# Rework of the batch-0 q/k bias path, the q/k form layout, the prologue order and PSUM ring, and the closing of the last column group

A Trainium2 kernel in Tile, reviewed for correctness before it was run.

## The reference

~~~python
import numpy as np
import jax
import jax.numpy as jnp
def _softmax(x, axis=-1):
    return jax.nn.softmax(x, axis=axis)
def _gelu(x):
    return jax.nn.gelu(x, approximate=True)
def _silu(x):
    return jax.nn.silu(x)
def _sigmoid(x):
    return jax.nn.sigmoid(x)
def _layernorm(x, axis=-1, eps=1e-5):
    m = jnp.mean(x, axis=axis, keepdims=True)
    v = jnp.var(x, axis=axis, keepdims=True)
    return (x - m) / jnp.sqrt(v + eps)
def _scatter_add(tgt, idx, src, axis=0):
    return tgt.at[idx].add(src)
def _segment_sum(src, seg, n):
    return jax.ops.segment_sum(src, seg, n)
kernel_name = 'mk_conv_seq_d1_conv_nhwc256_79adce'
def setup_inputs(seed: int = 0):
    np.random.seed(seed)
    _w = jnp.asarray
    def _rec_inputs():
        import jax
        import jax.numpy as jnp
        _gk = jax.random.key(seed)
        x = -0.0002928 + 1 * jax.random.normal(jax.random.fold_in(_gk, 1), (4, 64, 64, 256), jnp.float32)
        return x
    x = _rec_inputs()
    def _L0_conv_setup():
        import jax, jax.numpy as jnp
        import numpy as np
        key = jax.random.key(seed)
        ks = jax.random.split(key, 8)
        B, W, H, C = (4, 64, 64, 256)
        C2 = C // 2
        s = 0.05
        x = jax.random.normal(ks[0], (B, W, H, C), dtype=jnp.float32)
        Wq = jax.random.normal(ks[1], (C, C2), dtype=jnp.float32) * s
        bq = jax.random.normal(ks[2], (C2,), dtype=jnp.float32) * s
        Wk = jax.random.normal(ks[3], (C, C2), dtype=jnp.float32) * s
        bk = jax.random.normal(ks[4], (C2,), dtype=jnp.float32) * s
        Wv = jax.random.normal(ks[5], (C, C), dtype=jnp.float32) * s
        bv = jax.random.normal(ks[6], (C,), dtype=jnp.float32) * s
        gamma = jnp.array([0.5], dtype=jnp.float32)
        return {'x': x, 'Wq': Wq, 'bq': bq, 'Wk': Wk, 'bk': bk, 'Wv': Wv, 'bv': bv, 'gamma': gamma}
    _L0_conv_all = _L0_conv_setup()
    _L0_conv_in = {k: v for k, v in _L0_conv_all.items() if k in ('Wq', 'bq', 'Wk', 'bk', 'Wv', 'bv', 'gamma', )}
    del _L0_conv_all
    return {
        "x": x,
        "L0_conv_Wq": _L0_conv_in["Wq"],
        "L0_conv_bq": _L0_conv_in["bq"],
        "L0_conv_Wk": _L0_conv_in["Wk"],
        "L0_conv_bk": _L0_conv_in["bk"],
        "L0_conv_Wv": _L0_conv_in["Wv"],
        "L0_conv_bv": _L0_conv_in["bv"],
        "L0_conv_gamma": _L0_conv_in["gamma"],
    }
def reference(x, L0_conv_Wq, L0_conv_bq, L0_conv_Wk, L0_conv_bk, L0_conv_Wv, L0_conv_bv, L0_conv_gamma):
    import jax
    import jax.numpy as jnp
    def _L0_conv_ref(x, Wq, bq, Wk, bk, Wv, bv, gamma):
        import jax, jax.numpy as jnp
        import numpy as np
        B, W, H, C = x.shape
        N = W * H
        q = jnp.einsum('bwhc,cd->bwhd', x, Wq) + bq
        k = jnp.einsum('bwhc,cd->bwhd', x, Wk) + bk
        v = jnp.einsum('bwhc,cd->bwhd', x, Wv) + bv
        pq = q.reshape(B, -1, N)
        pk = k.reshape(B, -1, N)
        pv = v.reshape(B, -1, N)
        energy = jnp.einsum('bcn,bcm->bnm', pq, pk)
        attention = jax.nn.softmax(energy, axis=-1)
        out = jnp.einsum('bcm,bnm->bcn', pv, attention)
        out = out.reshape(B, W, H, C)
        return gamma * out + x
    def _gn(v, G=32, eps=1e-5):
        B_, H_, W_, C_ = v.shape
        g = v.reshape(B_, H_, W_, G, C_ // G)
        m = jnp.mean(g, axis=(1, 2, 4), keepdims=True)
        s = jnp.var(g, axis=(1, 2, 4), keepdims=True)
        return ((g - m) / jnp.sqrt(s + eps)).reshape(v.shape)
    def _ln_c(v, eps=1e-6):
        m = jnp.mean(v, axis=-1, keepdims=True)
        s = jnp.var(v, axis=-1, keepdims=True)
        return (v - m) / jnp.sqrt(s + eps)
    def _ln_t(v, eps=1e-5):
        m = jnp.mean(v, axis=-1, keepdims=True)
        s = jnp.var(v, axis=-1, keepdims=True)
        return (v - m) / jnp.sqrt(s + eps)
    def _to_tokens(v):
        B_, H_, W_, C_ = v.shape
        return v.reshape(B_, H_ * W_, C_)
    def _from_tokens(t, like):
        return t.reshape(like.shape)
    x = _L0_conv_ref(x, L0_conv_Wq, L0_conv_bq, L0_conv_Wk, L0_conv_bk, L0_conv_Wv, L0_conv_bv, L0_conv_gamma)
    return x
~~~

## The kernel before

This version passed the check below.

~~~python
from contextlib import ExitStack
from itertools import cycle
import concourse.bass as bass
import concourse.tile as tile
from concourse import mybir
from concourse.masks import make_identity
from concourse._compat import with_exitstack
F32 = mybir.dt.float32
F32R = mybir.dt.float32r
I32 = mybir.dt.int32
AF = mybir.ActivationFunctionType
ALU = mybir.AluOpType
AX = mybir.AxisListType
PSUM = bass.MemoryType.PSUM
DRAM = bass.MemoryType.DRAM
@with_exitstack
def kernel_body(
    ctx: ExitStack,
    tc: tile.TileContext,
    x: bass.AP,
    wq: bass.AP,
    bq: bass.AP,
    wk: bass.AP,
    bk: bass.AP,
    wv: bass.AP,
    bv: bass.AP,
    gamma: bass.AP,
    out: bass.AP,
):
    nc = tc.nc
    B, W, H, C = x.shape
    P = 128
    N = W * H
    C2 = C // 2
    NM = N // P
    KC = C // P
    NI = NM // 2
    Z_LOW, Z_HIGH = 2.0**-60, 2.0**80
    assert (C, C2, N, KC) == (256, P, 4096, 2)
    def columns(t, nb):
        return t.rearrange("b w h c -> b (w h c)").rearrange(
            "b (a s g f) -> b g a s f", a=P, s=2, f=nb
        )
    XB = 256
    xv = columns(x, XB)
    const = ctx.enter_context(tc.tile_pool(name="const", bufs=1))
    E = 2.0**-12
    UPPER = 1.0 - 2.0**-13
    REST = 1.0 / (1.0 + E)
    NB = 512
    NJ = NB // P
    NG = N // NB
    NU = NM // 2
    STEPS = NG * NU
    LOOK = 2
    xg, og = columns(x, NB), columns(out, NB)
    ident = const.tile([P, P], F32, name="ident")
    ones_r = const.tile([P, P], F32R, name="ones")
    ones = ones_r.bitcast(F32)
    again = const.tile([P, 1], I32, name="again")
    gam3 = const.tile([P, 3], F32, name="gam")
    gam, gam1, gam2 = (gam3[:, i : i + 1] for i in range(3))
    zs = const.tile([P, 1], F32, name="zs")
    rall = const.tile([P, B * NG, NJ], F32, name="rall")
    bias = const.tile([P, 2 * C2], F32, name="bias")
    bvs = const.tile([P, KC], F32, name="bvs")
    with ExitStack() as fast:
        fast.enter_context(tc.manual_schedule())
        pool = lambda name, bufs, **kw: fast.enter_context(
            tc.tile_pool(name=name, bufs=bufs, **kw)
        )
        qkv = pool("qkv", 1)
        ppool = pool("ppool", 2)
        work = pool("work", 2)
        kpool = pool("kpool", 3)
        dram = pool("dram", 2, space=DRAM)
        ps_e = pool("ps_e", 2, space=PSUM)
        ps_p = pool("ps_p", 1, space=PSUM)
        ps_o = pool("ps_o", 1, space=PSUM)
        vall = qkv.tile([P, NU, 3, 2, C], F32R, tag="v", name="v")
        wf = qkv.tile([P, 2, 3, KC, C], F32R, tag="wf", name="wf")
        zd, rd = (dram.tile([B * NG, NB], F32, tag=n, name=n, bufs=1) for n in ("zd", "rd"))
        xs4 = work.tile([P, 4, 2, XB], F32, tag="o", name="xs", bufs=1)
        raw = ppool.tile([P, 2, KC, C], F32, tag="x", name="raw")
        scaled = ppool.tile([P, 2, KC, C], F32, tag="x", name="scaled")
        nc.sync.dma_start(xs4[:, 0], xv[0, 0])
        nc.scalar.dma_start(raw[:, 0, :, :C2], wq.rearrange("(k p) d -> p k d", p=P))
        nc.scalar.dma_start(raw[:, 0, :, C2:], wk.rearrange("(k p) d -> p k d", p=P))
        nc.sync.dma_start(raw[:, 1], wv.rearrange("(k p) e -> p k e", p=P))
        nc.gpsimd.memset(zs, 1.0)
        bf = work.tile([P, 3, KC, 2, P], F32R, tag="xf", name="bf", bufs=1)
        bf, bh = (bf[:, 0, k].rearrange("p s a -> p (s a)") for k in range(KC))
        rows = work.tile([P, 2, XB], F32, tag="xin", name="rows", bufs=1)[:33, 0]
        nc.scalar.dma_start(rows[:, :C2], bq.partition_broadcast(33))
        nc.scalar.dma_start(rows[:, C2:], bk.partition_broadcast(33))
        for eh in range(KC):
            nc.gpsimd.dma_start(bvs[:, eh : eh + 1], bv[eh * P : (eh + 1) * P].unsqueeze(1))
        make_identity(nc, ident)
        nc.vector.tensor_scalar(ones_r, zs.to_broadcast([P, P]), 1.0, None, ALU.mult)
        nc.scalar.activation(zs, zs, AF.Exp)
        wp = ps_e.tile([P, P], F32, tag="e", name="wp")
        for _ in range(6):
            nc.tensor.matmul(wp, ones, ones, start=True, stop=True)
        nc.gpsimd.dma_start(gam, gamma.partition_broadcast(P))
        nc.gpsimd.dma_start(bias[:, :C2], bq.partition_broadcast(P))
        nc.gpsimd.dma_start(bias[:, C2:], bk.partition_broadcast(P))
        qd, kf, vf, units, loads, now = {}, {}, {}, {}, {}, {}
        active, stores = [], []
        def proceed():
            for pieces in list(active):
                if next(pieces, StopIteration) is StopIteration:
                    active.remove(pieces)
        def split(h, l, d, y):
            nc.scalar.activation(h, y, AF.Identity, scale=UPPER * E)
            yield
            for t, f in ((d, 1.0 / E + 1.0), (l, 1.0 / E)):
                nc.vector.scalar_tensor_tensor(t, h.bitcast(F32), -f, y, ALU.mult, ALU.add)
                yield
        def weights(w):
            y, c = scaled[:, w], E ** -(w + 1)
            nc.vector.tensor_scalar(y, raw[:, w], c, None, ALU.mult)
            h, l, d = (wf[:, w, f] for f in range(3))
            nc.scalar.activation(h, raw[:, w], AF.Identity, scale=UPPER * E * c)
            yield
            for t, f in ((d, 1.0 / E + 1.0), (l, 1.0 / E)):
                nc.vector.scalar_tensor_tensor(t, h.bitcast(F32), -f, y, ALU.mult, ALU.add)
                yield
        def image(b):
            for g in range(NG):
                qd[b, g] = dram.tile([P, NJ, 3, P], F32R, tag=f"qd{g}", name=f"qd_{b}_{g}")
            for t in range(NU):
                kf[b, t] = dram.tile([P, 2, 3, P], F32R, tag=f"kf{t}", name=f"kf_{b}_{t}")
                vf[b, t] = dram.tile([P, 3, 2, C], F32R, tag=f"vf{t}", name=f"vf_{b}_{t}")
        def bank(name, shape, b, ring):
            if b:
                tile_ = spare(name, shape)
                now["turn"] += 1
                return tile_
            pool, tag = next(rings[ring])
            return pool.tile(shape, F32, tag=tag, name=name)
        def spare(name, shape):
            pool, tag = now["banks"][now["turn"] % len(now["banks"])]
            return pool.tile(shape, F32, tag=tag, name=name)
        def load_x(b, i):
            if i >= NI:
                return
            if b == 0:
                t = xs4[:, i % 4]
            else:
                t = work.tile([P, 2, XB], F32, tag="xin", name=f"x_{b}_{i}", bufs=1)
            if b or i:
                nc.sync.dma_start(t, xv[b, i])
            loads["x", b, i] = t
        def transposed(b, i):
            xs = loads.pop(("x", b, i))
            tp = units["xt", b, i] = bank(f"xt_{b}_{i}", [P, KC, 2, P], b, 0)
            for k in range(KC):
                for s in range(2):
                    nc.tensor.transpose(tp[:, k, s, :], xs[:, s, k * P : (k + 1) * P], ident)
        def x_forms(b, i):
            y = units.pop(("xt", b, i))
            if b == 0:
                f = ppool.tile([P, 3, KC, 2, P], F32R, tag="ld", name=f"xf_{b}_{i}")
            else:
                f = work.tile([P, 3, KC, 2, P], F32R, tag="xf", name=f"xf_{b}_{i}", bufs=1)
            units["xf", b, i] = f
            h = f[:, 0]
            nc.scalar.activation(h, y, AF.Identity, scale=UPPER)
            yield
            nc.vector.scalar_tensor_tensor(f[:, 2], h.bitcast(F32), 1.0 + E, y, ALU.mult, ALU.subtract)
            yield
            nc.vector.tensor_tensor(f[:, 1], y, h.bitcast(F32), ALU.subtract)
            yield
        def products(b, i, w, fs):
            xf = units["xf", b, i]
            if fs[0] == 2:
                units[w, b, i] = bank(f"qv{w}_{b}_{i}", [P, 2, C], b, 1)
            to = units[w, b, i]
            for s in range(2):
                for f in fs:
                    for k in range(KC):
                        if w:
                            left, right = wf[:, 1, f, k, s * P : (s + 1) * P], xf[:, f, k]
                        else:
                            left, right = xf[:, f, k, s, :], wf[:, 0, f, k]
                        nc.tensor.matmul(
                            to[:, s, :],
                            left,
                            right.rearrange("p s a -> p (s a)") if w else right,
                            start=(f == 2 and s == k == 0),
                            stop=(f == 1 and k == KC - 1),
                            skip_group_check=True,
                        )
        def biased(i):
            to = units[0, 0, i]
            for s in range(2):
                nc.tensor.matmul(
                    to[:, s, :], ones_r, bf, start=False, stop=False,
                    skip_group_check=True,
                )
        def seed_qk(b, i):
            y = units[0, b, i]
            if b == 0:
                nc.scalar.activation(y, y, AF.Identity, scale=REST)
                return
            nc.vector.scalar_tensor_tensor(
                y, y, REST, bias.unsqueeze(1).to_broadcast([P, 2, C]), ALU.mult, ALU.add
            )
        def seed_v(b, i):
            y = units[1, b, i]
            for eh in range(KC):
                nc.scalar.activation(
                    y[:, eh, :], y[:, eh, :], AF.Identity, bias=bvs[:, eh : eh + 1], scale=REST
                )
        def qk_forms(b, i):
            y = units.pop((0, b, i))
            if b == 0 and i % 3 == 2:
                f = f3
            else:
                f = work.tile([P, 2, 3, C], F32R, tag="pf", name=f"f_{b}_{i}")
            h = f[:, :, 0, :]
            nc.scalar.activation(h, y, AF.Identity, scale=UPPER / 64)
            yield
            for j, s, op in ((1, -64.0, ALU.add), (2, 64.0 * (1.0 + E), ALU.subtract)):
                nc.vector.scalar_tensor_tensor(f[:, :, j, :], h.bitcast(F32), s, y, ALU.mult, op)
                yield
            for s in range(2):
                stores.append((kf[b, i // 2 + NU // 2 * s][:, i % 2], f[:, s, :, C2:]))
                stores.append((qd[b, i // NJ + NG // 2 * s][:, i % NJ], f[:, s, :, :C2]))
        def v_forms(b, i):
            y = units.pop((1, b, i))
            units.pop(("xf", b, i))
            if b == 0:
                f = vall[:, i]
            else:
                f = work.tile([P, 3, 2, C], F32R, tag="pf", name=f"vf_{b}_{i}")
            yield from split(f[:, 0], f[:, 1], f[:, 2], y)
            if b:
                stores.append((vf[b, i], f))
        def store():
            for to, f in stores:
                nc.gpsimd.dma_start(to, f)
            stores.clear()
        def load_v(b, t):
            nc.gpsimd.dma_start(vall[:, t], vf[b, t])
        def load_q(b, g):
            t = work.tile([P, NJ, 3, P], F32R, tag="q", name=f"q_{b}_{g}")
            nc.gpsimd.dma_start(t, qd[b, g])
            loads["q", b, g] = t
        def load_k(n):
            b, u = divmod(n, STEPS)
            if b < B:
                t = kpool.tile([P, 2, 3, P], F32R, tag="k", name=f"k_{b}_{u}")
                nc.gpsimd.dma_start(t, kf[b, u % NU])
                loads["k", n] = t
        def forms(n, i, f):
            b, u = divmod(n, STEPS)
            return loads["k", n][:, i, f, :], loads["q", b, u // NU][:, :, f, :]
        def cross(n):
            if n >= B * STEPS:
                return
            for i in range(2):
                e = units["e", n, i] = ps_e.tile([P, NB], F32, tag="e", name=f"e_{n}_{i}")
                nc.tensor.matmul(e, *forms(n, i, 2), start=True, stop=False, skip_group_check=True)
                nc.scalar.mul(e, e, -REST)
        def energy(n):
            if n >= B * STEPS:
                return
            if n % NU:
                x = ppool.tile([P, 2, NB], F32, tag="x", name=f"x_{n}")
            else:
                x = ppool.tile([P, 2, NB], F32, tag="s", name=f"s_{n // NU}")
            units[n] = x
            for i in range(2):
                e = units.pop(("e", n, i))
                for f in range(2):
                    nc.tensor.matmul(
                        e, *forms(n, i, f), start=False, stop=(f == 1), skip_group_check=True
                    )
                nc.scalar.activation(x[:, i, :], e, AF.Exp, scale=(1.0 + E) ** 3 / E)
        def upper(n):
            if n >= B * STEPS:
                return
            h = ppool.tile([P, 2, NB], F32R, tag="h", name=f"h_{n}", bufs=3)
            nc.scalar.activation(h, units[n], AF.Identity, scale=UPPER)
            units[n] = units[n], h
        def halves(n):
            if n >= B * STEPS:
                return
            x, h = units[n]
            if n % NU:
                s = now["s"]
                nc.vector.tensor_tensor(s, s, x, ALU.add)
            else:
                now["s"] = x
            def whole():
                nc.vector.tensor_tensor(s[:, 0, :], s[:, 0, :], s[:, 1, :], ALU.add)
                now["sum"] = s
            if n == B * STEPS - 1:
                whole()
            ld = ppool.tile([P, 2, 2, NB], F32R, tag="ld", name=f"ld_{n}")
            l, d = ld[:, 0], ld[:, 1]
            nc.vector.tensor_tensor(l, x, h.bitcast(F32), ALU.subtract)
            nc.vector.scalar_tensor_tensor(
                d, h.bitcast(F32), 1.0 + E, x, ALU.mult, ALU.subtract
            )
            if n % NU == NU - 1 and n < B * STEPS - 1:
                whole()
            units[n] = h, l, d
        def attend(n, j, order=(0, 1, 2)):
            t = n % NU
            if t == 0:
                for i, c in enumerate("ab"):
                    pool, tag = ps_o, f"{c}{j}"
                    if j and n >= (B - 1) * STEPS and n // NU % 2 == 0:
                        pool, tag = now["banks"][i]
                    now[c, j] = pool.tile([P, NB], F32, tag=tag, name=f"{c}{j}_{n // NU}")
            for f in order:
                to = now["ab"[f == 2], j]
                for i in range(2):
                    nc.tensor.matmul(
                        to,
                        vall[:, t, f, i, j * P : (j + 1) * P],
                        units[n][f][:, i, :],
                        start=(t == 0 and i == 0 and f != 1),
                        stop=(t == NU - 1 and i == 1 and f != 0),
                        skip_group_check=True,
                    )
        def emptied(n, j, banks=None):
            if j == 0:
                now["o"] = work.tile([P, 2, 2, NB], F32, tag="o", name=f"o_{n // NU}", bufs=1)
            for c, scale in enumerate((gam2, gam1)):
                nc.scalar.activation(
                    now["o"][:, c, j, :],
                    banks[c] if banks else now["ab"[c], j],
                    AF.Identity,
                    scale=scale,
                )
        def sum_forms(n):
            s = now["total"] = now["sum"]
            f = work.tile([P, 2, NB], F32R, tag="r", name=f"zf_{n // NU}", bufs=1)
            h, l = now["z"] = f[:, 0, :], f[:, 1, :]
            nc.scalar.activation(h, s[:, 0, :], AF.Identity, scale=UPPER)
            yield
            nc.vector.tensor_tensor(l, s[:, 0, :], h.bitcast(F32), ALU.subtract)
            yield
        def sums(n):
            if n + NU < (B - 1) * STEPS:
                zp = spare(f"z_{n // NU}", [P, NB])
            else:
                pool, tag = (ps_o, "b1") if n // NU % 2 else now["banks"][1]
                zp = pool.tile([P, NB], F32, tag=tag, name=f"z_{n // NU}")
            for f, x in enumerate(now["z"]):
                nc.tensor.matmul(zp, ones_r, x, start=(f == 0), stop=(f == 1))
            nc.scalar.copy(now["total"][0:1, 0, :], zp[0:1, :])
        def finish(n, o, s):
            b, g = divmod(n, NG)
            r4 = rall[:, n, :]
            row = lambda t: t[n : n + 1, :]
            spread = lambda t: row(t).rearrange("o (p j) -> (o p) j", j=NJ)
            nc.sync.dma_start(row(zd), s[0:1, 0, :])
            yield
            nc.sync.dma_start(r4, spread(zd))
            yield
            yield
            nc.vector.reciprocal(r4, r4)
            yield
            nc.sync.dma_start(spread(rd), r4)
            nc.vector.tensor_tensor(o[:, 0], o[:, 0], o[:, 1], ALU.add)
            yield
            r = work.tile([P, NB], F32, tag="r", name=f"r_{n}", bufs=1)
            nc.sync.dma_start(r, rd[n, :].partition_broadcast(P))
            yield
            yield
            nc.vector.tensor_tensor(
                o[:, 0], o[:, 0], r.unsqueeze(1).to_broadcast([P, 2, NB]), ALU.mult
            )
            yield
            nc.gpsimd.dma_start(o[:, 0], xg[b, g], accum_op=ALU.add)
            yield
            yield
            yield
            nc.sync.dma_start(og[b, g], o[:, 0])
        def inside(ok, r):
            nc.vector.tensor_scalar(ok, r, 1.0 / Z_HIGH, None, ALU.is_ge)
            nc.vector.scalar_tensor_tensor(ok, r, 1.0 / Z_LOW, ok, ALU.is_le, ALU.mult)
        def finish_last(n, xr):
            b, g = B - 1, NG - 1
            S = now["sum"][:, 0, :]
            f = work.tile([P, 2, NB], F32R, tag="r", name="zf_last", bufs=1)
            nc.scalar.activation(f[:, 0, :], S, AF.Identity, scale=UPPER)
            nc.vector.tensor_tensor(f[:, 1, :], S, f[:, 0, :].bitcast(F32), ALU.subtract)
            attend(n, 0)
            attend(n, 1, (2,))
            zp = ps_e.tile([P, NJ, 2], F32, tag="e", name="zp")
            for j in range(NJ):
                for i in range(2):
                    nc.tensor.matmul(
                        zp[:, j, :], f[:, i, j::NJ], ones_r[:, :2], start=(i == 0), stop=(i == 1)
                    )
            emptied(n, 0)
            o = now["o"]
            work_ = ppool.tile([P, 2, NB], F32, tag="x", name="last")
            r, ok = work_[:, 0], work_[:, 1, : B * NG * NJ]
            r4 = rall[:, B * NG - 1, :]
            nc.vector.reciprocal(r4, zp[:, :, 0])
            inside(ok, rall.rearrange("p n j -> p (n j)"))
            nc.vector.tensor_reduce(zs, ok, AX.X, ALU.min)
            nc.vector.tensor_tensor(o[:, 0, 0, :], o[:, 0, 0, :], o[:, 1, 0, :], ALU.add)
            attend(n, 1, (0,))
            rp = ps_e.tile([P, NJ, P], F32, tag="e", name="rp")
            for j in range(NJ):
                nc.tensor.matmul(
                    rp[:, j, :], r4[:, j : j + 1].to_broadcast([P, P]), ident, start=True, stop=True
                )
            np_ = ps_p.tile([P, 1], F32, tag="p0", name="np")
            nc.tensor.matmul(np_, ones, zs, start=True, stop=True)
            attend(n, 1, (1,))
            nc.scalar.copy(r.rearrange("p (q j) -> p q j", j=NJ), rp.rearrange("p j q -> p q j"))
            nc.scalar.activation(o[:, 1, 1, :], now["b", 1], AF.Identity, scale=gam1)
            nc.gpsimd.tensor_tensor(o[:, 0, 0, :], o[:, 0, 0, :], r, ALU.mult)
            nc.gpsimd.tensor_tensor(xr[:, 0, :], xr[:, 0, :], o[:, 0, 0, :], ALU.add)
            nc.sync.dma_start(og[b, g][:, 0], xr[:, 0, :])
            nc.vector.tensor_scalar(again, np_, P - 0.5, None, ALU.is_lt)
            y = o[:, 1, 1, :]
            nc.vector.scalar_tensor_tensor(y, now["a", 1], gam2, y, ALU.mult, ALU.add)
            nc.vector.tensor_tensor(y, y, r, ALU.mult)
            nc.vector.tensor_tensor(xr[:, 1, :], xr[:, 1, :], y, ALU.add)
            nc.sync.dma_start(og[b, g][:, 1], xr[:, 1, :])
        R = STEPS // NI
        def step(n, engine):
            if n < 0:
                return
            b, u = divmod(n, STEPS)
            i, r = divmod(u, R)
            b += 1
            made = now["made"]
            if engine == "pe" and b < B:
                if r == 0:
                    transposed(b, i)
                elif r == 3:
                    products(b, i, 0, (2,))
                elif r == 4:
                    products(b, i, 0, (0, 1))
                elif r == 5:
                    products(b, i, 1, (2,))
                elif r == 6:
                    products(b, i, 1, (0, 1))
            elif engine == "act" and b < B:
                if r == 1:
                    made["x"] = x_forms(b, i)
                    next(made["x"])
                    load_x(b, i + 1)
                elif r == 5:
                    made["qk"] = qk_forms(b, i)
                    next(made["qk"])
                elif r == 6:
                    seed_v(b, i)
                elif r == 7:
                    made["v"] = v_forms(b, i)
                    next(made["v"])
            elif engine == "dve":
                if r == 0 and "v" in made:
                    for _ in made.pop("v"):
                        pass
                if b < B:
                    if r in (1, 2):
                        next(made["x"])
                    elif r == 3:
                        seed_qk(b, i)
                    elif r == 5:
                        next(made["qk"])
                    elif r == 6:
                        for _ in made.pop("qk"):
                            pass
                    elif r == 7:
                        next(made["v"])
        now["made"] = {}
        now["turn"], now["banks"] = 0, [(ps_p, "p0"), (ps_p, "p1")]
        rings = cycle(now["banks"]), cycle([(ps_o, tag) for tag in ("a0", "a1", "b0", "b1")])
        image(0)
        f3 = work.tile([P, 2, 3, C], F32R, tag="q", name="f3")
        for i in range(4):
            load_x(0, i)
        nc.vector.tensor_scalar(bf, zs.to_broadcast([P, C]), 0.0, None, ALU.mult)
        transposed(0, 0)
        w0, w1, x0 = weights(0), weights(1), x_forms(0, 0)
        next(w0)
        next(x0)
        nc.scalar.activation(bh[:33], rows, AF.Identity, scale=UPPER)
        next(w0)
        next(x0)
        nc.gpsimd.tensor_copy(bf[:1], bh[:1].bitcast(F32))
        nc.gpsimd.tensor_tensor(bf[32:33], rows[32:], bh[32:33].bitcast(F32), ALU.subtract)
        nc.gpsimd.tensor_scalar(bvs, bvs, REST / E, None, ALU.mult)
        next(x0)
        next(w0)
        products(0, 0, 0, (2,))
        biased(0)
        seed_qk(0, 0)
        transposed(0, 1)
        next(w1)
        x1 = x_forms(0, 1)
        next(x1)
        next(w1)
        next(w1)
        for _ in x1:
            pass
        nc.gpsimd.tensor_scalar(bias, bias, REST, None, ALU.mult)
        nc.gpsimd.tensor_scalar(gam1, gam, 1.0 + E, None, ALU.mult)
        nc.gpsimd.tensor_scalar(gam2, gam1, 1.0 + E, None, ALU.mult)
        for i in range(NI):
            products(0, i, 0, (0, 1))
            qk = qk_forms(0, i)
            next(qk)
            if i == 0:
                products(0, 0, 1, (2,))
                seed_v(0, 0)
            products(0, i, 1, (0, 1))
            vs = v_forms(0, i)
            next(vs)
            xs = iter(())
            if i + 1 < NI:
                products(0, i + 1, 0, (2,))
                biased(i + 1)
                seed_qk(0, i + 1)
                products(0, i + 1, 1, (2,))
                seed_v(0, i + 1)
            if i + 2 < NI:
                transposed(0, i + 2)
                xs = x_forms(0, i + 2)
                next(xs)
            load_x(0, i + 4)
            for pieces in (qk, vs, xs):
                for _ in pieces:
                    pass
            store()
            if i in (7, 10):
                cross(i // 9)
            elif i in (8, 11):
                energy(i // 9)
            elif i in (9, 12):
                upper(i // 10)
            elif i == 14:
                halves(0)
            if i == 4:
                load_q(0, 0)
            if i in (4, 5, 6):
                load_k(i - 4)
            elif i in (8, 11):
                load_k(3 + i // 9)
        for n in range(B * STEPS):
            b, u = divmod(n, STEPS)
            g, t = divmod(u, NU)
            final = n == B * STEPS - 1
            if n == 0:
                image(1)
                load_x(1, 0)
            if u == STEPS - 5 and b + 2 < B:
                image(b + 2)
                load_x(b + 2, 0)
            if n == B * STEPS - 6:
                xr = ppool.tile([P, 2, NB], F32, tag="s", name="xr")
                nc.sync.dma_start(xr, xg[b, g])
            cross(n + LOOK)
            turn = t == NU - 1 and not final
            if t == 0 and n:
                upper(n + LOOK - 1)
            if turn:
                zf = sum_forms(n)
                next(zf)
            p = n - 4 if n < 16 else 2 * n - 20 if n < 24 else n + 4
            step(p, "act")
            if not final:
                attend(n, 0)
            energy(n + LOOK)
            load_k(n + LOOK + 3)
            store()
            late = n >= (B - 1) * STEPS
            if t == 0 and n:
                done = full
            if t == late and n > 1:
                emptied(n - 1 - late, 1, done)
            if turn:
                emptied(n, 0)
            else:
                upper(n + LOOK)
            step(p, "pe")
            if t == 2 * late and n > 2:
                sums(n - 1 - 2 * late)
                active.append(finish(n // NU - 1, now["o"], now["total"]))
            halves(n + 1)
            if turn:
                next(zf)
            step(p, "dve")
            if final:
                finish_last(n, xr)
                break
            attend(n, 1)
            full = now["a", 1], now["b", 1]
            if 16 <= n < 24:
                for engine in ("act", "pe", "dve"):
                    step(p + 1, engine)
            if t == 6 and n + NU < B * STEPS:
                load_q(*divmod(n // NU + 1, NG))
            if n >= STEPS - NU + 3 and (n - 3) // NU % NG == NG - 1 and (n - 3) // STEPS + 1 < B:
                load_v((n - 3) // STEPS + 1, (n - 3) % NU)
            proceed()
    NB = 512
    NG = N // NB
    NJ = NB // P
    NP = NM // 2
    with tc.If(nc.values_load(again[0:1, 0:1]) > 0), ExitStack() as general:
        pool = lambda name, bufs, **kw: general.enter_context(
            tc.tile_pool(name=name, bufs=bufs, **kw)
        )
        xpool, xtpool, qkv = pool("gx", 2), pool("gxt", 2), pool("gqkv", 1)
        ppool, work = pool("gp", NP + 2), pool("gw", 1)
        wqk_sb = qkv.tile([P, KC, 2 * C2], F32, tag="wqk", name="wqk_sb")
        nc.sync.dma_start(wqk_sb[:, :, :C2], wq.rearrange("(k p) d -> p k d", p=P))
        nc.sync.dma_start(wqk_sb[:, :, C2:], wk.rearrange("(k p) d -> p k d", p=P))
        wv_sb = qkv.tile([P, KC, C], F32, tag="wv", name="wv_sb")
        nc.sync.dma_start(wv_sb, wv.rearrange("(k p) e -> p k e", p=P))
        bqk_sb = qkv.tile([P, 2 * C2], F32, tag="bqk", name="bqk_sb")
        nc.gpsimd.dma_start(bqk_sb[:, :C2], bq.partition_broadcast(P))
        nc.gpsimd.dma_start(bqk_sb[:, C2:], bk.partition_broadcast(P))
        bv_sb = qkv.tile([P, KC], F32, tag="bv", name="bv_sb")
        for eh in range(KC):
            nc.gpsimd.dma_start(bv_sb[:, eh : eh + 1], bv[eh * P : (eh + 1) * P].unsqueeze(1))
        ps_s = pool("gs", 2, space=PSUM)
        ps_t = pool("gt", 2, space=PSUM)
        ps_o = pool("go", 1, space=PSUM)
        class Projection:
            def __init__(self, b, xpool, psum, xt_out, qk_out, v_out):
                self.b, self.xpool, self.psum = b, xpool, psum
                self.xt_out, self.qk_out, self.v_out = xt_out, qk_out, v_out
                self.xs, self.xt = {}, {}
            def load(self, g):
                if g < NI and g not in self.xs:
                    self.xs[g] = self.xpool.tile([P, 2, XB], F32, tag="x", name=f"x_{self.b}_{g}")
                    nc.sync.dma_start(self.xs[g], xv[self.b, g])
            def transposed(self, i):
                for g in range(i, i + 2):
                    self.load(g)
                pool, tag = self.psum()
                tp = pool.tile([P, KC, 2, P], F32, tag=tag, name=f"xt_{self.b}_{i}")
                for k in range(KC):
                    for s in range(2):
                        nc.tensor.transpose(
                            tp[:, k, s, :],
                            self.xs[i][:, s, k * P : (k + 1) * P],
                            ident,
                        )
                self.xt[i] = self.xt_out(i)
                nc.scalar.copy(self.xt[i], tp)
            def qk(self, i):
                pool, tag = self.psum()
                qk = pool.tile([P, 2, 2 * C2], F32, tag=tag, name=f"qk_{self.b}_{i}")
                for s in range(2):
                    for k in range(KC):
                        nc.tensor.matmul(
                            qk[:, s, :],
                            self.xt[i][:, k, s, :],
                            wqk_sb[:, k, :],
                            start=(k == 0),
                            stop=(k == KC - 1),
                        )
                for dst, o in self.qk_out(i):
                    w = dst.shape[2]
                    nc.vector.tensor_tensor(
                        dst,
                        qk[:, :, o : o + w],
                        bqk_sb[:, o : o + w].unsqueeze(1).to_broadcast([P, 2, w]),
                        ALU.add,
                    )
            def v(self, i):
                pool, tag = self.psum()
                vp = pool.tile([P, KC, C], F32, tag=tag, name=f"v_{self.b}_{i}")
                for eh in range(KC):
                    for k in range(KC):
                        nc.tensor.matmul(
                            vp[:, eh, :],
                            wv_sb[:, k, eh * P : (eh + 1) * P],
                            self.xt[i][:, k].rearrange("p s a -> p (s a)"),
                            start=(k == 0),
                            stop=(k == KC - 1),
                        )
                to, bias, scale = self.v_out(i)
                for eh in range(KC):
                    nc.scalar.activation(
                        to[:, eh, :],
                        vp[:, eh, :],
                        AF.Identity,
                        bias=bias[:, eh : eh + 1],
                        scale=scale,
                    )
        for b in range(B):
            pvT = qkv.tile([P, NM, C], F32, tag="pvT", name=f"gpvT_{b}")
            pq = qkv.tile([P, NM, P], F32, tag="pq", name=f"gpq_{b}")
            pk = qkv.tile([P, NM, P], F32, tag="pk", name=f"gpk_{b}")
            pqf = pq.rearrange("p j d -> p (j d)")
            pr = Projection(
                b,
                xpool,
                lambda: (ps_t, "t"),
                lambda i: xtpool.tile([P, KC, 2, P], F32, tag="xt", name=f"gxt_{b}_{i}"),
                lambda i: ((pq[:, i::NI, :], 0), (pk[:, i::NI, :], C2)),
                lambda i: (pvT[:, 2 * i : 2 * i + 2, :], bv_sb, 1.0),
            )
            for i in range(NI):
                pr.transposed(i)
                pr.qk(i)
                pr.v(i)
            for g in range(NG):
                ps = []
                mx = work.tile([P, 2, NB], F32, tag="mx", name=f"gmx_{b}_{g}")
                for t in range(NP):
                    sp = ps_s.tile([P, 2, NB], F32, tag="s", name=f"gs_{b}_{g}_{t}")
                    for h in range(2):
                        nc.tensor.matmul(
                            sp[:, h, :],
                            pk[:, 2 * t + h, :],
                            pqf[:, g * NB : (g + 1) * NB],
                            start=True,
                            stop=True,
                        )
                    p = ppool.tile([P, 2, NB], F32, tag="p", name=f"gp_{b}_{g}_{t}")
                    nc.scalar.copy(p, sp)
                    ps.append(p)
                    nc.vector.tensor_tensor(mx, mx if t else p, p, ALU.max)
                m1 = work.tile([P, NB], F32, tag="m1", name=f"gm1_{b}_{g}")
                nc.vector.tensor_tensor(m1, mx[:, 0, :], mx[:, 1, :], ALU.max)
                tp = ps_t.tile([P, NJ, P], F32, tag="t", name=f"gmt_{b}_{g}")
                for j in range(NJ):
                    nc.tensor.transpose(tp[:, j, :], m1[:, j * P : (j + 1) * P], ident)
                cm = work.tile([P, NJ], F32, tag="cm", name=f"gcm_{b}_{g}")
                nc.vector.tensor_reduce(cm, tp, AX.X, ALU.max)
                diag = work.tile([P, NJ, P], F32, tag="diag", name=f"gdiag_{b}_{g}")
                nc.vector.tensor_tensor(
                    diag,
                    ident.unsqueeze(1).to_broadcast([P, NJ, P]),
                    cm.unsqueeze(2).to_broadcast([P, NJ, P]),
                    ALU.mult,
                )
                sb = ps_t.tile([P, NB], F32, tag="t", name=f"gsb_{b}_{g}")
                nc.tensor.matmul(
                    sb, ones, diag.rearrange("p j n -> p (j n)"), start=True, stop=True
                )
                shift = work.tile([P, NB], F32, tag="shift", name=f"gshift_{b}_{g}")
                nc.vector.tensor_copy(shift, sb)
                ssum = work.tile([P, 2, NB], F32, tag="ssum", name=f"gssum_{b}_{g}")
                acc = [
                    ps_o.tile([P, NB], F32, tag=f"o{s}", name=f"go{s}_{b}_{g}")
                    for s in range(2)
                ]
                for t, p in enumerate(ps):
                    nc.vector.tensor_tensor(
                        p, p, shift.unsqueeze(1).to_broadcast([P, 2, NB]), ALU.subtract
                    )
                    nc.scalar.activation(p, p, AF.Exp)
                    if t == 0:
                        nc.vector.tensor_copy(ssum, p)
                    else:
                        nc.vector.tensor_tensor(ssum, ssum, p, ALU.add)
                    for h in range(2):
                        for s in range(2):
                            nc.tensor.matmul(
                                acc[s],
                                pvT[:, 2 * t + h, s * P : (s + 1) * P],
                                p[:, h, :],
                                start=(t == h == 0),
                                stop=(2 * t + h == NM - 1),
                            )
                xr = xpool.tile([P, 2, NB], F32, tag="xr", name=f"gxr_{b}_{g}")
                nc.sync.dma_start(xr, xg[b, g])
                nc.vector.tensor_tensor(ssum[:, 0, :], ssum[:, 0, :], ssum[:, 1, :], ALU.add)
                zb = ps_t.tile([P, NB], F32, tag="t", name=f"gzb_{b}_{g}")
                nc.tensor.matmul(zb, ones, ssum[:, 0, :], start=True, stop=True)
                r = work.tile([P, NB], F32, tag="r", name=f"gr_{b}_{g}")
                nc.vector.reciprocal(r, zb)
                for s in range(2):
                    y = work.tile([P, NB], F32, tag="y", name=f"gy_{b}_{g}_{s}")
                    nc.vector.scalar_tensor_tensor(y, r, gam, acc[s], ALU.mult, ALU.mult)
                    nc.vector.tensor_tensor(xr[:, s, :], xr[:, s, :], y, ALU.add)
                nc.sync.dma_start(og[b, g], xr)
_INS = [
    "x", "L0_conv_Wq", "L0_conv_bq", "L0_conv_Wk", "L0_conv_bk",
    "L0_conv_Wv", "L0_conv_bv", "L0_conv_gamma",
]
_OUT = (4, 64, 64, 256)
def kernel(**inputs):
    import numpy as _np
    import concourse.bacc as _bacc
    from concourse.bass_utils import run_bass_kernel_spmd as _run
    nc = _bacc.Bacc("TRN2", target_bir_lowering=False, num_devices=1)
    arrays, args = {}, []
    for name in _INS:
        a = _np.ascontiguousarray(inputs[name])
        arrays[f"in_{name}_dram"] = a
        args.append(
            nc.dram_tensor(
                f"in_{name}_dram", a.shape, mybir.dt.from_np(a.dtype), kind="ExternalInput"
            ).ap()
        )
    args.append(nc.dram_tensor("out_0_dram", _OUT, F32, kind="ExternalOutput").ap())
    with tile.TileContext(nc) as tc:
        kernel_body(tc, *args)
    r = _run(nc, [arrays], core_ids=[0])
    return r.results[0]["out_0_dram"]
~~~

## The change

The revision shortens the prologue and tail of the fast attention path. The batch-0 q/k bias becomes an operand already scaled by `REST`, whose matmul closes the accumulation group after the `(0, 1)` products instead of delaying the seed. The q/k forms are laid out as `[P, 2, 2, 3, P]`, so each store to DRAM moves one contiguous run per partition, and the PSUM ring order frees `a0`/`b0` first for the first attention step. The last group computes its reciprocals in plain column order, so the broadcast row is used straight from PSUM.

~~~diff
--- before.py
+++ after.py
@@ -88,17 +88,18 @@
         nc.scalar.dma_start(raw[:, 0, :, C2:], wk.rearrange("(k p) d -> p k d", p=P))
         nc.sync.dma_start(raw[:, 1], wv.rearrange("(k p) e -> p k e", p=P))
         nc.gpsimd.memset(zs, 1.0)
         bf = work.tile([P, 3, KC, 2, P], F32R, tag="xf", name="bf", bufs=1)
-        bf, bh = (bf[:, 0, k].rearrange("p s a -> p (s a)") for k in range(KC))
+        bf = bf[:, 0, 0].rearrange("p s a -> p (s a)")
         rows = work.tile([P, 2, XB], F32, tag="xin", name="rows", bufs=1)[:33, 0]
-        nc.scalar.dma_start(rows[:, :C2], bq.partition_broadcast(33))
-        nc.scalar.dma_start(rows[:, C2:], bk.partition_broadcast(33))
+        nc.vector.memset(rows, 0.0)
         for eh in range(KC):
             nc.gpsimd.dma_start(bvs[:, eh : eh + 1], bv[eh * P : (eh + 1) * P].unsqueeze(1))
         make_identity(nc, ident)
         nc.vector.tensor_scalar(ones_r, zs.to_broadcast([P, P]), 1.0, None, ALU.mult)
         nc.scalar.activation(zs, zs, AF.Exp)
+        nc.scalar.dma_start(rows[::32, :C2], bq.partition_broadcast(2))
+        nc.scalar.dma_start(rows[::32, C2:], bk.partition_broadcast(2))
         wp = ps_e.tile([P, P], F32, tag="e", name="wp")
         for _ in range(6):
             nc.tensor.matmul(wp, ones, ones, start=True, stop=True)
         nc.gpsimd.dma_start(gam, gamma.partition_broadcast(P))
@@ -187,17 +188,16 @@
                             to[:, s, :],
                             left,
                             right.rearrange("p s a -> p (s a)") if w else right,
                             start=(f == 2 and s == k == 0),
-                            stop=(f == 1 and k == KC - 1),
+                            stop=(f == 1 and k == KC - 1 and (b > 0 or w == 1)),
                             skip_group_check=True,
                         )
         def biased(i):
             to = units[0, 0, i]
             for s in range(2):
                 nc.tensor.matmul(
-                    to[:, s, :], ones_r, bf, start=False, stop=False,
-                    skip_group_check=True,
+                    to[:, s, :], ones_r, bf, start=False, stop=True, skip_group_check=True,
                 )
         def seed_qk(b, i):
             y = units[0, b, i]
             if b == 0:
@@ -212,22 +212,24 @@
                 nc.scalar.activation(
                     y[:, eh, :], y[:, eh, :], AF.Identity, bias=bvs[:, eh : eh + 1], scale=REST
                 )
         def qk_forms(b, i):
-            y = units.pop((0, b, i))
+            y = units.pop((0, b, i)).rearrange("p s (w a) -> p s w a", w=2)
             if b == 0 and i % 3 == 2:
                 f = f3
             else:
-                f = work.tile([P, 2, 3, C], F32R, tag="pf", name=f"f_{b}_{i}")
-            h = f[:, :, 0, :]
+                f = work.tile([P, 2, 2, 3, P], F32R, tag="pf", name=f"f_{b}_{i}")
+            h = f[:, :, :, 0, :]
             nc.scalar.activation(h, y, AF.Identity, scale=UPPER / 64)
             yield
             for j, s, op in ((1, -64.0, ALU.add), (2, 64.0 * (1.0 + E), ALU.subtract)):
-                nc.vector.scalar_tensor_tensor(f[:, :, j, :], h.bitcast(F32), s, y, ALU.mult, op)
+                nc.vector.scalar_tensor_tensor(
+                    f[:, :, :, j, :], h.bitcast(F32), s, y, ALU.mult, op
+                )
                 yield
             for s in range(2):
-                stores.append((kf[b, i // 2 + NU // 2 * s][:, i % 2], f[:, s, :, C2:]))
-                stores.append((qd[b, i // NJ + NG // 2 * s][:, i % NJ], f[:, s, :, :C2]))
+                stores.append((kf[b, i // 2 + NU // 2 * s][:, i % 2], f[:, s, 1]))
+                stores.append((qd[b, i // NJ + NG // 2 * s][:, i % NJ], f[:, s, 0]))
         def v_forms(b, i):
             y = units.pop((1, b, i))
             units.pop(("xf", b, i))
             if b == 0:
@@ -287,24 +289,29 @@
         def halves(n):
             if n >= B * STEPS:
                 return
             x, h = units[n]
-            if n % NU:
-                s = now["s"]
-                nc.vector.tensor_tensor(s, s, x, ALU.add)
-            else:
-                now["s"] = x
+            def summed():
+                if n % NU:
+                    s = now["s"]
+                    nc.vector.tensor_tensor(s, s, x, ALU.add)
+                else:
+                    now["s"] = x
             def whole():
+                s = now["sum"] = now["s"]
                 nc.vector.tensor_tensor(s[:, 0, :], s[:, 0, :], s[:, 1, :], ALU.add)
-                now["sum"] = s
+            if n not in (1, 2):
+                summed()
             if n == B * STEPS - 1:
                 whole()
             ld = ppool.tile([P, 2, 2, NB], F32R, tag="ld", name=f"ld_{n}")
             l, d = ld[:, 0], ld[:, 1]
             nc.vector.tensor_tensor(l, x, h.bitcast(F32), ALU.subtract)
             nc.vector.scalar_tensor_tensor(
                 d, h.bitcast(F32), 1.0 + E, x, ALU.mult, ALU.subtract
             )
+            if n in (1, 2):
+                summed()
             if n % NU == NU - 1 and n < B * STEPS - 1:
                 whole()
             units[n] = h, l, d
         def attend(n, j, order=(0, 1, 2)):
@@ -395,38 +402,44 @@
             zp = ps_e.tile([P, NJ, 2], F32, tag="e", name="zp")
             for j in range(NJ):
                 for i in range(2):
                     nc.tensor.matmul(
-                        zp[:, j, :], f[:, i, j::NJ], ones_r[:, :2], start=(i == 0), stop=(i == 1)
+                        zp[:, j, :],
+                        f[:, i, j * P : (j + 1) * P],
+                        ones_r[:, :2],
+                        start=(i == 0),
+                        stop=(i == 1),
                     )
-            emptied(n, 0)
-            o = now["o"]
-            work_ = ppool.tile([P, 2, NB], F32, tag="x", name="last")
-            r, ok = work_[:, 0], work_[:, 1, : B * NG * NJ]
+            attend(n, 1, (0,))
+            o = work.tile([P, 2, NB], F32, tag="o", name="o_last", bufs=1)
+            y0, y1 = o[:, 0, :], o[:, 1, :]
+            nc.scalar.activation(y0, now["a", 0], AF.Identity, scale=gam2)
+            nc.scalar.activation(y1, now["b", 1], AF.Identity, scale=gam1)
+            nc.vector.scalar_tensor_tensor(y0, now["b", 0], gam1, y0, ALU.mult, ALU.add)
+            ok = ppool.tile([P, 2, NB], F32, tag="x", name="last")[:, 0, : B * NG * NJ]
             r4 = rall[:, B * NG - 1, :]
             nc.vector.reciprocal(r4, zp[:, :, 0])
             inside(ok, rall.rearrange("p n j -> p (n j)"))
             nc.vector.tensor_reduce(zs, ok, AX.X, ALU.min)
-            nc.vector.tensor_tensor(o[:, 0, 0, :], o[:, 0, 0, :], o[:, 1, 0, :], ALU.add)
-            attend(n, 1, (0,))
-            rp = ps_e.tile([P, NJ, P], F32, tag="e", name="rp")
+            rp = ps_e.tile([P, NB], F32, tag="e", name="rp")
             for j in range(NJ):
                 nc.tensor.matmul(
-                    rp[:, j, :], r4[:, j : j + 1].to_broadcast([P, P]), ident, start=True, stop=True
+                    rp[:, j * P : (j + 1) * P],
+                    r4[:, j : j + 1].to_broadcast([P, P]),
+                    ident,
+                    start=True,
+                    stop=True,
                 )
             np_ = ps_p.tile([P, 1], F32, tag="p0", name="np")
             nc.tensor.matmul(np_, ones, zs, start=True, stop=True)
             attend(n, 1, (1,))
-            nc.scalar.copy(r.rearrange("p (q j) -> p q j", j=NJ), rp.rearrange("p j q -> p q j"))
-            nc.scalar.activation(o[:, 1, 1, :], now["b", 1], AF.Identity, scale=gam1)
-            nc.gpsimd.tensor_tensor(o[:, 0, 0, :], o[:, 0, 0, :], r, ALU.mult)
-            nc.gpsimd.tensor_tensor(xr[:, 0, :], xr[:, 0, :], o[:, 0, 0, :], ALU.add)
+            nc.vector.tensor_tensor(y0, y0, rp, ALU.mult)
+            nc.gpsimd.tensor_tensor(xr[:, 0, :], xr[:, 0, :], y0, ALU.add)
             nc.sync.dma_start(og[b, g][:, 0], xr[:, 0, :])
+            nc.vector.scalar_tensor_tensor(y1, now["a", 1], gam2, y1, ALU.mult, ALU.add)
+            nc.vector.tensor_tensor(y1, y1, rp, ALU.mult)
             nc.vector.tensor_scalar(again, np_, P - 0.5, None, ALU.is_lt)
-            y = o[:, 1, 1, :]
-            nc.vector.scalar_tensor_tensor(y, now["a", 1], gam2, y, ALU.mult, ALU.add)
-            nc.vector.tensor_tensor(y, y, r, ALU.mult)
-            nc.vector.tensor_tensor(xr[:, 1, :], xr[:, 1, :], y, ALU.add)
+            nc.vector.tensor_tensor(xr[:, 1, :], xr[:, 1, :], y1, ALU.add)
             nc.sync.dma_start(og[b, g][:, 1], xr[:, 1, :])
         R = STEPS // NI
         def step(n, engine):
             if n < 0:
@@ -476,55 +489,58 @@
                     elif r == 7:
                         next(made["v"])
         now["made"] = {}
         now["turn"], now["banks"] = 0, [(ps_p, "p0"), (ps_p, "p1")]
-        rings = cycle(now["banks"]), cycle([(ps_o, tag) for tag in ("a0", "a1", "b0", "b1")])
+        rings = cycle(now["banks"]), cycle([(ps_o, tag) for tag in ("a0", "b0", "a1", "b1")])
         image(0)
-        f3 = work.tile([P, 2, 3, C], F32R, tag="q", name="f3")
+        f3 = work.tile([P, 2, 2, 3, P], F32R, tag="q", name="f3")
         for i in range(4):
             load_x(0, i)
         nc.vector.tensor_scalar(bf, zs.to_broadcast([P, C]), 0.0, None, ALU.mult)
         transposed(0, 0)
         w0, w1, x0 = weights(0), weights(1), x_forms(0, 0)
         next(w0)
         next(x0)
-        nc.scalar.activation(bh[:33], rows, AF.Identity, scale=UPPER)
+        nc.scalar.activation(bf[:33], rows, AF.Identity, scale=UPPER * REST)
         next(w0)
         next(x0)
-        nc.gpsimd.tensor_copy(bf[:1], bh[:1].bitcast(F32))
-        nc.gpsimd.tensor_tensor(bf[32:33], rows[32:], bh[32:33].bitcast(F32), ALU.subtract)
-        nc.gpsimd.tensor_scalar(bvs, bvs, REST / E, None, ALU.mult)
         next(x0)
         next(w0)
+        nc.vector.scalar_tensor_tensor(
+            bf[32:33], rows[32:], REST, bf[32:33].bitcast(F32), ALU.mult, ALU.subtract
+        )
+        nc.gpsimd.tensor_scalar(bvs, bvs, REST / E, None, ALU.mult)
         products(0, 0, 0, (2,))
-        biased(0)
         seed_qk(0, 0)
         transposed(0, 1)
         next(w1)
         x1 = x_forms(0, 1)
         next(x1)
         next(w1)
+        next(x1)
         next(w1)
-        for _ in x1:
-            pass
+        next(x1)
         nc.gpsimd.tensor_scalar(bias, bias, REST, None, ALU.mult)
         nc.gpsimd.tensor_scalar(gam1, gam, 1.0 + E, None, ALU.mult)
         nc.gpsimd.tensor_scalar(gam2, gam1, 1.0 + E, None, ALU.mult)
         for i in range(NI):
             products(0, i, 0, (0, 1))
+            biased(i)
             qk = qk_forms(0, i)
             next(qk)
             if i == 0:
                 products(0, 0, 1, (2,))
                 seed_v(0, 0)
+                products(0, 1, 0, (2,))
+                seed_qk(0, 1)
             products(0, i, 1, (0, 1))
             vs = v_forms(0, i)
             next(vs)
             xs = iter(())
             if i + 1 < NI:
-                products(0, i + 1, 0, (2,))
-                biased(i + 1)
-                seed_qk(0, i + 1)
+                if i:
+                    products(0, i + 1, 0, (2,))
+                    seed_qk(0, i + 1)
                 products(0, i + 1, 1, (2,))
                 seed_v(0, i + 1)
             if i + 2 < NI:
                 transposed(0, i + 2)
~~~

## The check

The check is the build for the chip, then a run in the instruction-level simulator with its race detector on. The run must end, and the outputs must be finite and agree with the reference within bounds. The ways it can end:

A. it passes
B. a data race: two accesses to the same memory (SBUF, PSUM or DRAM) that nothing orders, a PSUM bank conflict among them
C. a semaphore race: a wait that different increments can meet, or an increment or clear that is not ordered with a wait and can change what the wait sees
D. deadlock or hang: instructions wait on each other for ever, whether the build finds the cycle, the simulator stops, or the run times out
E. NaN or inf turns up in an output or on the way
F. wrong values: finite, but they differ from the reference by more than the check allows
G. a read of memory that was never written or still holds another tile's data, or an access out of bounds
H. the build refuses the kernel: no space, an operand or instruction that the hardware rules do not allow, or a check of the builder such as low-precision accumulation
I. the chip stops the program with an error

## The review, before the run

**Bias rows (least trusted).** `nc.vector.memset(rows, 0.0)` writes partitions 0–32 × 256. The two scalar-queue DMAs then overwrite `rows[::32, ...]`, which is partitions 0 and 32.
- Slicing 33 rows by 32 gives two, matching `partition_broadcast(2)`. The earlier `pq[:, i::NI, :]` already needs the same rounding up.
- The stepped dimension is dim 0. The Trainium skill's DMA page says the descriptor generator takes the partition from there; the forbidden form steps partitions in a later dim.
- The footprints overlap, so memset → DMA → `activation(bf[:33], rows, ...)` is ordered, and the activation reads no unwritten byte.
- What remains is whether the builder accepts a partition step of 32 on a DMA. No earlier line shows one.

**Bias value.** `bf` is zeroed on all 128 partitions. ACT then writes h = round(UPPER·REST·b) on rows 0 and 32, and zeros on rows 1–31. DVE rewrites row 32 as REST·b − h. `ones_r` sums the column to REST·b.
- Before, the unscaled bias went in ahead of the seed, which multiplied by `REST`. Now it goes in after the seed, already scaled, so the result is the same.
- All three row-32 operands start in one quadrant.

**PSUM group.** For b = 0, w = 0, `start` is set only on the first f = 2 matmul. That clears the bank's bits, and the f = 2 matmuls set them on both halves. The ACT seed leaves the bits alone. The `(0, 1)` products and `biased(i)` therefore accumulate, and `stop=True` sits on the last matmul of each half.

**Ring a0, b0, a1, b1.** Allocation runs qk0→a0, v0→b0, qk1→a1, v1→b1, qk2→a0.
- Reuse of a0 comes at i = 1, after i = 0 drained its `qk` pieces.
- i = 15 ends on a1/b1, which `attend(0, 1)` needs later than a0/b0.
- `products(0, 1, 0, (2,))` runs at i = 0 and is skipped later by `if i:`, so it happens once. All three `x1` pieces precede it.
- `xf_0_2` reuses `xf_0_0`'s slot after `products(0, 0, 1, (0, 1))`, its last reader.

**Generator counts.** `w0`, `w1`, `x0` and `x1` each get three `next` calls, matching their three yields.

**Form layout.** `f[:, :, :, j, :]` has steps 768, 384, 1 over counts 2, 2, 128. Since 768 = 2·384, s and w merge into 4 × 384, leaving two free dims; `y` is contiguous. `x_forms` already passes three-free-dim operands to the same instruction.
- w = 0 is q and w = 1 is k, matching `f[:, s, 0]` → `qd` and `f[:, s, 1]` → `kf`.
- The size stays at 1536 words, so tags "pf" and "q" do not grow.

**`halves`.** For n = 1 and 2 the running sum moves after `l` and `d`. Neither writes `x`, and `now["s"]` was set at n = 0. Slot reuse by `x_3` and `x_4` is emitted after `halves(1)` and `halves(2)`. `whole()` now fetches `now["s"]` itself, still after `summed()`.

**Tail layout.** `f[:, i, j * P : (j + 1) * P]` puts the sum of column j·128+p at (p, j). The `rp` matmul writes r4[q, j] to column j·128+q, so `rp` is in output order. The other `rall` groups use another order, but `inside` and the minimum ignore order.

**Tail arithmetic and order.**
- a·gam2 + b·gam1 is kept for both halves.
- Each DVE operation has at most one PSUM tensor input; GpSimd sees only SBUF.
- `y0` waits for `attend(n, 0)`, and `y1` for the f = 2 matmuls already issued.
- PE waits for `r4` only after work that `r4` does not depend on in reverse, so no cycle forms.
- `a1`, `b1`, `rp` and `np_` are separate banks; `zp` and `rp` take the two "e" slots.
- `o_last` needs the single "o" slot. The previous `finish` needs 12 calls and gets 13 `proceed()` calls (t = 2…14), so its last store is already emitted.

Chances: A 87%, B 2%, C 1%, D 2%, E 1%, F 2%, G 1%, H 4%, I 0%.

Forecast: A.

## The result

The version passed the check. It also gave the right result on a Trainium2 chip.

## Which parts matter

Each of these was run through the same check:

- the change without its part at lines 92 to 191 (from `bf, bh = (bf[:, 0, k].rearrange("p s a -> p (s a)") for k in range(KC)`) of the kernel before: produced NaN or inf ("NonfiniteError: dt.float32@e_0_0_637_set:[[512, 128], [1, 512]]_acted has 19234 nonfinite elements, 29.3487548828125%")
- the change without its part at lines 198 to 221 (from `to[:, s, :], ones_r, bf, start=False, stop=False,`) of the kernel before: was refused by the build ("IndexError: too many indices for AP: access pattern is 4-dimensional, but 5 were indexed /   line 824, in kernel: kernel_body(tc, *args) /   line 552, in kernel_body: for _ in pieces:")
- the change without its part at lines 399 to 428 (from `zp[:, j, :], f[:, i, j::NJ], ones_r[:, :2], start=(i == 0), stop=(i ==`) of the kernel before: passed the check

## Why

**Bias rows.** Before, the scaled copy went into a scratch view; only its row 0 was copied to `bf`, and the remainder was computed into row 32 of `bf`. Now `nc.scalar.activation(bf[:33], rows, AF.Identity, scale=UPPER * REST)` writes rows 0 to 32 of the matmul operand itself.

`ones_r` sums over every partition, so rows 1 to 31 must be zero. `nc.vector.memset(rows, 0.0)` provides that, and the two DMAs write only `rows[::32, ...]`. They overlap the memset and precede the activation in code order, so Tile orders all three. The memset also means the activation reads no unwritten byte.

Row 0 then holds h and row 32 holds `REST`·b − h, so the column sum is `REST`·b.

The run without lines 92 to 191 decides this place. It restores `partition_broadcast(33)` while the later activation still writes all of `bf[:33]`. Rows 0 to 31 each hold h and row 32 holds the remainder, so the bias comes out about 32 times too large.

In the reference the same bias repeats over the 128 summed rows. The bias term of the energy is then about 128·(32·0.05)² ≈ 328 times the product of two normal draws. fp32 exp overflows near 88, which takes a product above about 0.27, true of roughly three pairs in ten. The tool reported 29.3% nonfinite in `e_0_0`. The same part also holds the `stop` condition of `products`, so that run does not separate the two; the arithmetic points to the rows.

**Bias position.** The bias now follows the seed, whose `REST` scaling no longer touches it, so `REST` moved into the bias itself. Leaving `REST` out of the `scalar_tensor_tensor` that makes row 32 would have made the bias wrong by a factor of 1 + 2^-12; the scale in the activation cancels in the sum h + (`REST`·b − h) (not run).

The accumulation is sound. The f = 2 matmuls set the written-bits on both halves, the ScalarE seed leaves them set, and `products(0, i, 0, (0, 1))` and `biased(i)` add. `biased` is called once in each trip.

**Form layout.** `qk_forms`, its stores and `f3` must all change shape together. The run without lines 198 to 221 restores the 4-D tile and `h` but keeps `f[:, :, :, j, :]`, and the build stops with an IndexError. It proves only that the parts must match. It says nothing about `stop=True` in `biased`, which was taken back along with them. The store pairing is closed by the code: index 0 is q and goes to `qd`, index 1 is k and goes to `kf`.

**Prologue order and PSUM ring.** Allocation gives qk0 a0, v0 b0, qk1 a1, v1 b1, then qk2 a0 in trip i = 1. Trip i = 0 drains `qk` and `vs` before that. Projection 15 lands on a1 and b1, so a0 and b0 are free first for `attend(0, 0)`. `if i:` keeps the early `products(0, 1, 0, (2,))` from being issued twice. A repeat would take another ring bank and replace the entry in `units` (not run).

**Running sum.** For n = 1 and 2 the addition moves behind `l` and `d`, which only read `x`. `x_3` is first written in loop step n = 1 and `halves(1)` is issued in step n = 0; `x_4` and `halves(2)` are one step later.

**Tail.** The matmul slice `f[:, i, j * P : (j + 1) * P]` and the target `rp[:, j * P : (j + 1) * P]` use one column order, so `rp` needs no permutation. The old `rp[:, j, :]` addressed the same columns; the permutation sat in the copy to `r`. Changing the slice without dropping that permutation, or the reverse, would have scrambled the reciprocals (not run). With the whole tail as before, lines 399 to 428, the kernel also passed, so the rewrite is not needed for correctness.

**Not settled.** No run isolates the two `stop` flags, the ring order, the `halves` move or the partition step of 32 on its own.

## On a chip

This version also gave the right result on a Trainium2 chip, so for that run nothing stays open about values. The simulator pass alone would leave open real engine timing. The check counts PSUM bank conflicts among the races; on a chip, the Trainium skill's PSUM page says, two engines in one bank and quadrant at once raise an error, and colliding reads mostly get wrong data. Here the code keeps the tail's ScalarE, VectorE and TensorE work in separate PSUM tiles or orders it through data dependencies.

## The review in hindsight

The forecast was right. The step that decided it is the one under bias value: "ACT then writes h = round(UPPER·REST·b) on rows 0 and 32, and zeros on rows 1–31." The run without lines 92 to 191 breaks that property and ends in nonfinite values.

The review gave least trust to the bias rows, which is the right area, but for another reason: whether a DMA with a partition step of 32 would be accepted. It was accepted. The larger dependence was on the memset, because `ones_r` sums every row of `bf`. The review used that fact without naming it as the point of danger.

One sentence is a real weakness: "PE waits for `r4` only after work that `r4` does not depend on in reverse" closes the deadlock question without giving the order. In the code PE issues the `zp` matmuls, then `attend(n, 1, (0,))`, then `rp`. `r4` takes its data from `zp` and on VectorE follows the `y0` addition, whose PSUM inputs come from `attend(n, 0)`, issued before `zp`; nothing before `rp` on PE needs `r4`.

## What to carry to other kernels

When a matmul with a ones operand folds a few useful rows into a sum, check every other partition of the operand being summed for exact zeros, and check it again when a copy of selected rows becomes one wide write. When an addend moves across a scaling step, move the scale with it. When a tile gains a dimension, change its allocation, its views, its stores and any tile standing in for it together. A part that can be put back as it was and still passes, like the tail here, is not needed for the pass, but an error in its new form could still have failed the check.
